# A change to a kernel

A Trainium2 kernel in Tile for eight cores. Each change is traced through the code before it is run; then its result is given, and at the end why.

## The inputs

From the reference program:

~~~python
kernel_name = 'mk_conv_seq_d2_conv_nhwc256_95fdbd'
~~~

The reference program's inputs, by name, type and shape, before any split over the cores:

~~~text
x: bfloat16 [4, 64, 256, 256]
L0_conv_z: bfloat16 [1, 256, 33]
L0_conv_Xw1: bfloat16 [33, 64]
L0_conv_Xb1: bfloat16 [64]
L0_conv_Xw2: bfloat16 [64, 64]
L0_conv_Xb2: bfloat16 [64]
L0_conv_Xw3: bfloat16 [64, 64]
L0_conv_Xb3: bfloat16 [64]
L0_conv_Xwo: bfloat16 [64, 64]
L0_conv_Xfreq: bfloat16 [1, 64]
L0_conv_Yw1: bfloat16 [33, 64]
L0_conv_Yb1: bfloat16 [64]
L0_conv_Yw2: bfloat16 [64, 64]
L0_conv_Yb2: bfloat16 [64]
L0_conv_Yw3: bfloat16 [64, 64]
L0_conv_Yb3: bfloat16 [64]
L0_conv_Ywo: bfloat16 [64, 64]
L0_conv_Yfreq: bfloat16 [1, 64]
L0_conv_bias: bfloat16 [64]
~~~

## The kernel

This version passes the check below.

~~~python
import math
import numpy as np
import ml_dtypes
import concourse.bass as bass
from concourse import mybir
from concourse.libnrt import PhysicalAddress, get_dma_mask_from_physical, logical_to_physical_core_id
BF = mybir.dt.bfloat16
F32 = mybir.dt.float32
ALU = mybir.AluOpType
ACT = mybir.ActivationFunctionType
POOL = mybir.EngineType.Pool
B, C, H, W = 4, 64, 256, 256
NCH = 8
NSAMP = -(-B * H * W // 9)
OFF = [4 * b % 9 for b in range(B)]
PW = 1160
IX = 136
MAGIC = 12582912.0
ROWS = 4096
def input_shard_spec():
    ax = ("core_a", "core_b", "hbm")
    return {
        "L0_conv_Xwo": (None, ax),
        "L0_conv_Ywo": (None, ax),
    }
def few(mask, n=4):
    bits = [i for i in range(32) if mask >> i & 1][:n]
    return sum(1 << i for i in bits)
def _decay_table():
    t = np.linspace(0.0, 1.0, 256).astype(np.float32)
    deltas = np.linspace(math.log(0.01) / 1.5, math.log(0.01) / 0.3, 64).astype(np.float32)
    d = np.exp(-t[None, :] * np.abs(deltas)[:, None]).astype(np.float32)
    tab = np.zeros((8, 16, 256), np.float32)
    for r in range(8):
        tab[r, 0:8] = d[8 * r:8 * r + 8] / 512.0
        tab[r, 8:16] = d[8 * r:8 * r + 8]
    return tab.reshape(128, 256)
def rev(ap, start, n):
    return bass.AP(ap.tensor, ap.offset + start, [list(ap.ap[0]), [-1, n]])
def kernel(tc, ins, outs):
    nc = tc.nc
    out = outs[0]
    x = ins["x"]
    L = lambda n: ins["L0_conv_" + n]
    dec_d = nc.inline_tensor(_decay_table(), name="decay_tab")
    idb_d = nc.inline_tensor(np.eye(128, dtype=np.float32).astype(ml_dtypes.bfloat16), name="ident_b")
    idf_np = np.zeros((128, 4, 64), np.float32)
    idf_np[0:64, 0] = idf_np[64:128, 0] = np.eye(64)
    idf_np[0:64, 1] = idf_np[0:64, 2] = 1.5 * np.eye(64)
    idf_np[0:64, 3] = 0.01 * np.eye(64)
    idf_d = nc.inline_tensor(idf_np.reshape(128, 256), name="ident_f")
    yd = [nc.dram_tensor(f"yd{b}", [NCH, H * W], BF) for b in range(B)]
    pid = nc.sync.partition_id()
    keep = tc.sbuf_pool(name="keep", bufs=1)
    keepp = keep.__enter__()
    X = [keepp.tile([128, ROWS], BF, name=f"X{b}") for b in range(B)]
    O = X
    Xr = [keepp.tile([128, ROWS], BF, name=f"Xr{b}") for b in range(B)]
    BD = keepp.tile([128, 128], BF, name="BD")
    BR = keepp.tile([128, 128], BF, name="BR")
    nb = keepp.tile([128, 1], F32, name="nb")
    psA = tc.psum_pool(name="psA", bufs=2)
    psa = psA.__enter__()
    convc = tc.sbuf_pool(name="conv", bufs=1)
    cp = convc.__enter__()
    xs = [cp.tile([128, NCH, 2, 256], BF, name=f"xs{b}") for b in range(B)]
    A = [cp.tile([128, 2, PW], BF, name=f"A{c}") for c in range(NCH)]
    TX = [cp.tile([128, 256], BF, name=f"TX{c}") for c in range(NCH)]
    TY = [cp.tile([128, 424], BF, name=f"TY{c}") for c in range(NCH)]
    XS = cp.tile([128, 9, NCH, 32], BF, name="XS")
    Cs = cp.tile([128, 8, NCH, 36], BF, name="Cs")
    Z = cp.tile([128, 9, NCH, 36], BF, name="Z")
    idx = cp.tile([128, 432], BF, name="idx")
    idb = idx[:, IX:IX + 128]
    bcol = cp.tile([128, 1], BF, name="bcol")
    bcolf = cp.tile([128, 1], F32, name="bcolf")
    idf = cp.tile([128, 4, 64], F32, name="idf")
    z_sb = cp.tile([128, 2, 33], BF, name="z_sb")
    zT = cp.tile([33, 256], F32, name="zT")
    W1b = cp.tile([33, 128], BF, name="W1b")
    W1 = cp.tile([33, 128], F32, name="W1")
    W23b = cp.tile([128, 2, 64], BF, name="W23b")
    WOb = cp.tile([128, 8], BF, name="WOb")
    W2 = cp.tile([128, 128], F32, name="W2")
    W3 = cp.tile([128, 128], F32, name="W3")
    WO = cp.tile([128, 16], F32, name="WO")
    brow = cp.tile([1, 3, 128], BF, name="brow")
    ones1 = cp.tile([1, 128], BF, name="ones1")
    browf = cp.tile([1, 3, 128], F32, name="browf")
    ones1f = cp.tile([1, 256], F32, name="ones1f")
    frow = cp.tile([1, 128], BF, name="frow")
    fqB = cp.tile([128, 128], F32, name="fqB")
    biasb = cp.tile([1, 8], BF, name="biasb")
    biasc = cp.tile([128, 8], F32, name="biasc")
    dec = cp.tile([16, 256], F32, name="dec")
    hrev = cp.tile([16, 512], BF, name="hrev")
    G = cp.tile([128, 65], F32, name="G")
    Gall = cp.tile([128, 8, 65], F32, name="Gall")
    ones64 = cp.tile([64, 128], F32, name="ones64")
    sched = tc.manual_schedule()
    sched.__enter__()
    sy, sc, gp = nc.sync, nc.scalar, nc.gpsimd
    zd = L("z") if len(L("z").shape) == 2 else L("z")[0]
    def load_x(b, h):
        src = x[b, bass.ds(pid * NCH + 4 * h, 4)].rearrange("c (k p) w -> p (c k) w", p=128)
        sy.dma_start(out=xs[b][:, 4 * h:4 * h + 4], in_=src)
    def load_rows(b):
        for q in range(2):
            src = x[b, :, bass.ds(pid * 32 + 16 * q, 16), :].rearrange("c r w -> c (r w)")
            sy.dma_start(out=Xr[b][64 * q:64 * q + 64, :], in_=src)
    nc.vector.memset(ones1[:], 1.0)
    nc.vector.memset(ones1f[:], 1.0)
    sc.dma_start(out=idb, in_=idb_d[:, :])
    sy.dma_start(out=z_sb[:], in_=zd.rearrange("(a p) e -> p a e", p=128))
    gp.dma_start(out=frow[0:1, 0:64], in_=L("Xfreq")[:, :])
    gp.dma_start(out=frow[0:1, 64:128], in_=L("Yfreq")[:, :])
    sc.dma_start(out=W1b[:, 0:64], in_=L("Xw1")[:, :])
    sy.dma_start(out=W1b[:, 64:128], in_=L("Yw1")[:, :])
    for k, n in enumerate("XY"):
        sc.dma_start(out=brow[0:1, 0, 64 * k:64 * k + 64], in_=L(f"{n}b1")[None, :])
    warm = cp.tile([1, 8], F32, name="warm")
    nc.scalar.activation(warm[:], ones1[0:1, 0:8], ACT.Sin)
    for l in range(1, 3):
        for k, n in enumerate("XY"):
            gp.dma_start(out=brow[0:1, l, 64 * k:64 * k + 64], in_=L(f"{n}b{l + 1}")[None, :])
    load_x(0, 0)
    for k, n in enumerate("XY"):
        sy.dma_start(out=W23b[64 * k:64 * k + 64, 0, :], in_=L(n + "w2")[:, :])
    load_x(1, 0)
    for k, n in enumerate("XY"):
        sy.dma_start(out=W23b[64 * k:64 * k + 64, 1, :], in_=L(n + "w3")[:, :])
    load_x(2, 0)
    for k, n in enumerate("XY"):
        sy.dma_start(out=WOb[64 * k:64 * k + 64, :], in_=L(n + "wo")[:, :])
    sy.dma_start(out=dec[:], in_=dec_d[bass.ds(pid * 16, 16), :])
    sy.dma_start(out=biasb[:], in_=L("bias")[bass.ds(pid * NCH, NCH)][None, :])
    load_x(3, 0)
    nc.vector.memset(W2[:], 0.0)
    nc.vector.memset(W3[:], 0.0)
    nc.vector.memset(WO[:], 0.0)
    gp.memset(idx[:, 0:IX], 0.0)
    gp.memset(idx[:, IX + 128:432], 0.0)
    gp.memset(hrev[:, 256:512], 0.0)
    gp.memset(XS[:, :, :, 29:32], 0.0)
    gp.memset(XS[:, 4:9, :, 0], 0.0)
    for c in range(NCH):
        gp.memset(TY[c][:, 0:8], 0.0)
        gp.memset(TY[c][:, 264:424], 0.0)
        for k in range(2):
            a = A[c][:, k, :]
            gp.memset(bass.AP(a.tensor, a.offset + 256, [list(a.ap[0]), [288, 4], [1, 40]]), 0.0)
    gp.memset(Z[:, 8, :, :], 1.0)
    gp.memset(ones64[:], 1.0)
    gp.memset(BD[:], 0.0)
    gp.memset(BR[:], 0.0)
    with tc.sbuf_pool(name="mlp", bufs=2) as mp:
        pz = psa.tile([33, 256], BF, name="pz", tag="m")
        for a in range(2):
            nc.tensor.transpose(pz[:, 128 * a:128 * a + 128], z_sb[:, a, :], idb)
        nc.vector.tensor_copy(zT[:], pz[:])
        pf = psa.tile([128, 128], F32, name="pf", tag="c")
        nc.tensor.matmul(pf[:], ones1[:], frow[:], start=True, stop=True)
        nc.vector.tensor_scalar(fqB[:], pf[:], 1.0 / (2.0 * math.pi), None, ALU.mult)
        nc.vector.tensor_tensor(W1[:], W1b[:], fqB[0:33, :], ALU.mult)
        pms = [psa.tile([128, 256], F32, name="pm", tag=t) for t in ("s1", "s2", "c")]
        def scaled_bias(l):
            nc.vector.tensor_tensor(browf[:, l, :], brow[:, l, :], fqB[0:1, :], ALU.mult)
            nc.tensor.matmul(pms[l][:], browf[0:1, l, :], ones1f[:], start=True, stop=False)
        scaled_bias(0)
        def widen(l):
            for k in range(2):
                p = slice(64 * k, 64 * k + 64)
                if l < 2:
                    nc.vector.tensor_tensor((W2, W3)[l][p, p], W23b[p, l, :], fqB[p, p], ALU.mult)
                else:
                    nc.vector.tensor_copy(WO[p, 8 * k:8 * k + 8], WOb[p, :])
        hprev = [zT[:, 0:128], zT[:, 128:256]]
        for l, Wl in enumerate((W1, W2, W3)):
            hn = []
            for f in range(2):
                nc.tensor.matmul(pms[l][:, 128 * f:128 * f + 128], Wl[:], hprev[f], start=False, stop=(f == 1))
            for f in range(2):
                pm = pms[l][:, 128 * f:128 * f + 128]
                t = mp.tile([128, 128], F32, name="t", tag=f"t{f}")
                nf = mp.tile([128, 128], F32, name="nf", tag=f"nf{f}")
                h = mp.tile([128, 128], F32, name="h", tag=f"h{f}")
                nc.vector.tensor_scalar(t[:], pm, MAGIC, None, ALU.add)
                nc.vector.scalar_tensor_tensor(nf[:], t[:], MAGIC, pm, ALU.subtract, ALU.subtract)
                nc.scalar.activation(h[:], nf[:], ACT.Sin, scale=-6.283185)
                hn.append(h[:])
            if l < 2:
                scaled_bias(l + 1)
            hprev = hn
            widen(l)
        po = psa.tile([16, 256], F32, name="po", tag="m")
        for f in range(2):
            nc.tensor.matmul(po[:, 128 * f:128 * f + 128], WO[:], hprev[f], start=True, stop=True)
        nc.vector.tensor_tensor(rev(hrev[:, :], 255, 256), po[:], dec[:], ALU.mult)
    def strip_src(row):
        s = hrev[row:row + 1, :]
        return bass.AP(s.tensor, s.offset, [list(s.ap[0]), [1, 128], [1, 256]])
    def strips(c):
        sy.dma_start(out=TX[c][:], in_=strip_src(c))
        gp.dma_start(out=TY[c][:, 8:264], in_=strip_src(8 + c))
    load_x(0, 1)
    strips(0)
    strips(1)
    for c in range(2, 5):
        load_x(c - 1, 1)
        strips(c)
    for c in range(5, NCH):
        strips(c)
    sc.dma_start(out=bcol[0:64, :], in_=L("bias")[:, None])
    sc.dma_start(out=bcol[64:128, :], in_=L("bias")[:, None])
    for b in range(B):
        load_rows(b)
    sc.dma_start(out=idf[:], in_=idf_d[:, :].rearrange("p (a s) -> p a s", a=4))
    pb = psa.tile([128, 8], F32, name="pb", tag="m")
    nc.tensor.matmul(pb[:], ones1[:], biasb[:], start=True, stop=True)
    nc.vector.tensor_copy(biasc[:], pb[:])
    gp.tensor_copy(bcolf[:], bcol[:])
    def sampled_x(h):
        for t in range(3):
            px = psa.tile([128, 3, 4, 32], F32, name="px", tag="c")
            for u in range(3):
                s = 3 * t + u
                i0 = 0 if s < 4 else 1
                for hc in range(2):
                    for b in range(B):
                        j = IX + (2 * s) % 9 - OFF[b] - 128 * hc
                        xv = xs[b][:, 4 * h, hc, :]
                        src = bass.AP(xv.tensor, xv.offset + s + 252 - 9 * i0, [list(xv.ap[0]), [512, 4], [-9, 29 - i0]])
                        nc.tensor.matmul(px[32 * b:32 * b + 32, u, :, i0:29], idx[:, j:j + 280:9], src, start=(hc == 0), stop=(hc == 1))
            bb = biasc[:, 4 * h:4 * h + 4]
            for s0, s1, i0 in ((3 * t, min(3 * t + 3, 4), 0), (max(3 * t, 4), 3 * t + 3, 1)):
                if s1 <= s0:
                    continue
                bv = bass.AP(bb.tensor, bb.offset, [list(bb.ap[0]), [0, s1 - s0], [1, 4], [0, 29 - i0]])
                nc.vector.tensor_tensor(XS[:, s0:s1, 4 * h:4 * h + 4, i0:29], px[:, s0 - 3 * t:s1 - 3 * t, :, i0:29], bv, ALU.mult)
    def stage1(c, b):
        p1 = psa.tile([128, 2, 256], F32, name="p1", tag=("s1", "s2")[b % 2])
        for wc in range(2):
            nc.tensor.matmul(p1[:, wc, :], xs[b][:, c, 0, 128 * wc:128 * wc + 128], rev(TX[c][:, :], 255, 256), start=True, stop=False)
            nc.tensor.matmul(p1[:, wc, 128:256], xs[b][:, c, 1, 128 * wc:128 * wc + 128], rev(TX[c][:, :], 255, 128), start=False, stop=True)
        o = 288 * b + OFF[b]
        if b % 2:
            nc.vector.tensor_copy(A[c][:, :, o:o + 256], p1[:])
        else:
            nc.scalar.copy(A[c][:, :, o:o + 256], p1[:])
    def sampled(c):
        pc = psa.tile([128, 8, 36], F32, name="pc", tag="c")
        for t in range(3):
            n = (16, 4)[t == 2]
            for k in range(3):
                for g in range(4):
                    s, m0 = (8, 32 * g) if t == 2 else (4 * t + g, 0)
                    r = (2 * s) % 9
                    if k < 2:
                        j = 8 + 3 - s + 128 * k
                        lhs = TY[c][:, j:j + 280:9]
                        av = A[c][:, k, :]
                        src = bass.AP(av.tensor, av.offset + r + 9 * m0, [list(av.ap[0]), [9 * n, 8], [9, n]])
                    else:
                        lhs = XS[:, s, c, :]
                        src = idx[:, IX + m0:IX + m0 + 8 * n].rearrange("p (d j) -> p d j", d=8)
                    nc.tensor.matmul(pc[32 * g:32 * g + 32, :, 16 * t:16 * t + n], lhs, src, start=(k == 0), stop=(k == 2))
        if c % 2:
            nc.vector.tensor_copy(Cs[:, :, c, :], pc[:])
        else:
            nc.scalar.copy(Cs[:, :, c, :], pc[:])
    sampled_x(0)
    pwm = psa.tile([128, 256], F32, name="pwm", tag="m")
    for _ in range(6):
        nc.tensor.matmul(pwm[:], idb, idx[:, 0:256], start=True, stop=True)
    for c in range(NCH):
        for b in range(B):
            stage1(c, b)
        if c == 3:
            sampled_x(1)
        if c % 2 == 0 and c > 0:
            sampled(c - 2)
            sampled(c - 1)
    sampled(NCH - 2)
    sampled(NCH - 1)
    nc.scalar.activation(warm[:], ones1[0:1, 0:8], ACT.Sqrt)
    images = iter([(b, c) for b in range(B) for c in range(NCH)])
    done = [0] * B
    sent = [False] * B
    pair = [None]
    def bulk(n=1, act=None):
        for _ in range(n):
            b, c = next(images)
            on_act = (c % 2 == 0) if act is None else act
            p2 = psa.tile([128, 2, 256], F32, name="p2", tag=("s1", "s2")[c % 2])
            o = 288 * b + OFF[b]
            for e in range(2):
                nc.tensor.matmul(p2[:, e, :], A[c][:, 0, o + 128 * e:o + 128 * e + 128], rev(TY[c][:, :], 8 + 255, 256), start=True, stop=False)
                nc.tensor.matmul(p2[:, e, 128:256], A[c][:, 1, o + 128 * e:o + 128 * e + 128], rev(TY[c][:, :], 8 + 255, 128), start=False, stop=True)
            if c % 2 == 0:
                pair[0] = yp.tile([128, 2, 2, 256], BF, name="y", tag="y")
            y = pair[0]
            (nc.scalar.copy if on_act else nc.vector.tensor_copy)(y[:, c % 2], p2[:])
            if c % 2:
                dst = yd[b][c - 1:c + 1].rearrange("c (e p w) -> p (c e) w", e=2, w=256)
                sy.dma_start(out=dst, in_=y[:].rearrange("p c e w -> p (c e) w"))
            done[b] += 1
    def apply(b):
        for k in range(8):
            pa = psa.tile([128, 512], F32, name="pa", tag=("s1", "s2")[k % 2])
            f = slice(512 * k, 512 * k + 512)
            nc.tensor.matmul(pa[:], BR[:], Xr[b][:, f], start=True, stop=False)
            nc.tensor.matmul(pa[:], BD[:], X[b][:, f], start=False, stop=True)
            o = O[b][:, 512 * k:512 * k + 512]
            if k % 2 == 0:
                nc.scalar.activation(o, pa[:], ACT.Identity, bias=nb[:])
            else:
                nc.vector.tensor_scalar(o, pa[:], nb[:], None, ALU.add)
    ov = out.rearrange("b c h w -> b c (h w)")
    def store_piece(r, b, tile, f0, f1):
        dst = ov[b, :, 2 * r * ROWS:2 * (r + 1) * ROWS].rearrange("c (q f) -> q c f", q=2)[:, :, f0:f1]
        sy.dma_start(out=dst, in_=tile[:, f0:f1])
    def store(b):
        for h in range(2):
            store_piece(0, b, O[b], 2048 * h, 2048 * h + 2048)
    yp_c = tc.sbuf_pool(name="yp", bufs=4)
    yp = yp_c.__enter__()
    np_c = tc.sbuf_pool(name="nsp", bufs=2)
    npl = np_c.__enter__()
    with tc.collective(replica_groups=[list(range(8))], shared_outs=[Z[:], Gall[:]] + [t[:] for t in X], sems=6) as cc:
        inc = cc.remote_dma_broadcast_einops(Z[:, 0:8], Cs[:], remote_sem=cc.sems[0], rearrange="R p S c j -> S p R c j")
        cc.wait_inc(cc.sems[0], inc, acquire=[Z[:]])
        def send_bulk(b):
            sent[b] = True
            i = cc.remote_dma_broadcast_einops(X[b][:], yd[b][:, :], remote_sem=cc.sems[2 + b], rearrange="R c (S q f) -> S (q R c) f", sizes={"q": 2, "f": ROWS})
            cc.wait_inc(cc.sems[2 + b], i, acquire=[X[b][:]])
        bulk(8)
        pg = psa.tile([128, 72], F32, name="pg", tag="c")
        for j in range(36):
            nc.tensor.matmul(pg[64 * (j % 2):64 * (j % 2) + 64, :], Z[:, 0:8, :, j].rearrange("p r c -> p (r c)"), Z[:, 0:9, :, j].rearrange("p r c -> p (r c)"), start=(j < 2), stop=(j >= 34))
        nc.scalar.copy(G[:], pg[:, 0:65])
        inc = cc.remote_dma_broadcast_einops(Gall[:], G[:], remote_sem=cc.sems[1], repeat="R p f -> S p R f")
        cc.wait_inc(cc.sems[1], inc, acquire=[Gall[:]])
        bulk(8)
        send_bulk(0)
        I64, I15, I15x2, I001 = idf[0:64, 0, :], idf[0:64, 1, :], idf[0:64, 1:3, :].rearrange("p a f -> p (a f)"), idf[0:64, 3, :]
        def fill(n=1):
            bulk(n, act=False)
            for b in range(1, B):
                if done[b] == 8 and not sent[b]:
                    send_bulk(b)
        def small(name, shape):
            return npl.tile(shape, F32, name=name, tag=name)
        def product(name, P, R, n=64):
            t = psa.tile([64, n], F32, name=name, tag="m")
            nc.tensor.matmul(t[:], I15, R, start=True, stop=False)
            nc.tensor.matmul(t[:], P, R, start=False, stop=True)
            return t
        gr = small("gr", [128, 65])
        nc.vector.tensor_reduce(gr[:], Gall[:].rearrange("p r f -> p f r"), mybir.AxisListType.X, ALU.add)
        pgs = psa.tile([64, 65], F32, name="pgs", tag="m")
        nc.tensor.matmul(pgs[:], idf[:, 0, :], gr[:], start=True, stop=True)
        cov = small("cov", [64, 64])
        nc.vector.scalar_tensor_tensor(cov[:], pgs[:, 0:64], 1.0 / NSAMP, I001, ALU.mult, ALU.add)
        Zc = small("Zc0", [64, 65])
        nc.scalar.mul(Zc[:, 64:65], pgs[:, 64:65], 1.0 / NSAMP)
        nc.scalar.copy(Zc[:, 0:64], I64)
        sq = small("sq", [64, 64])
        rss = small("rss", [64, 1])
        nc.vector.scalar_tensor_tensor(sq[:], cov[:], 1.0, cov[:], ALU.mult, ALU.mult, accum_out=rss[:])
        pc2 = psa.tile([64, 64], F32, name="pc2", tag="m")
        nc.tensor.matmul(pc2[:], cov[:], cov[:], start=True, stop=True)
        pn = psa.tile([128, 1], F32, name="pn", tag="c")
        nc.tensor.matmul(pn[:], ones64[:], rss[:], start=True, stop=True)
        nrm = small("nrm", [128, 2])
        inv = small("inv", [128, 2])
        C2 = small("C2", [64, 64])
        C3 = small("C3", [64, 64])
        nc.scalar.activation(nrm[:, 0:1], pn[:], ACT.Sqrt)
        nc.scalar.copy(C2[:], pc2[:])
        nc.vector.reciprocal(inv[:, 0:1], nrm[:, 0:1])
        pc3 = psa.tile([64, 64], F32, name="pc3", tag="m")
        nc.tensor.matmul(pc3[:], cov[:], C2[:], start=True, stop=True)
        a = inv[0:64, 0:1]
        ch = small("ch", [64, 64])
        nc.vector.tensor_scalar(ch[:], cov[:], -1.125, None, ALU.mult)
        P0 = small("P0", [64, 64])
        nc.vector.tensor_scalar(P0[:], cov[:], a, -0.5, ALU.mult, ALU.mult)
        nc.vector.tensor_scalar(C3[:], pc3[:], a, -0.125, ALU.mult, ALU.mult)
        nc.vector.scalar_tensor_tensor(C3[:], C2[:], 0.75, C3[:], ALU.mult, ALU.add)
        nc.vector.scalar_tensor_tensor(C3[:], C3[:], a, ch[:], ALU.mult, ALU.add)
        P = small("P1", [64, 64])
        nc.vector.tensor_scalar(P[:], C3[:], a, None, ALU.mult)
        fill(2)
        nc.scalar.activation(nrm[:, 1:2], nrm[:, 0:1], ACT.Sqrt)
        nc.vector.reciprocal(inv[:, 1:2], nrm[:, 1:2])
        pz0 = product("pz0", P0[:], Zc[:], 65)
        Zc = small("Zc1", [64, 65])
        nc.vector.tensor_copy(Zc[:], pz0[:])
        for it in range(1, 4):
            pS = product("pS", P[:], P[:])
            S = small(f"S{it}", [64, 64])
            nc.scalar.copy(S[:], pS[:])
            fill()
            pP = product("pP", P[:], S[:])
            Pn = small(f"P{it + 1}", [64, 2, 64])
            if it < 3:
                nc.scalar.copy(Pn[:, 0, :], pP[:])
            else:
                pv = pP[:]
                nc.scalar.copy(Pn[:], bass.AP(pv.tensor, pv.offset, [list(pv.ap[0]), [0, 2], [1, 64]]))
            pZ = product("pZ", P[:], Zc[:], 65)
            Zc = small(f"Zc{it + 1}", [64, 65])
            nc.vector.tensor_copy(Zc[:], pZ[:])
            if it < 3:
                fill()
            P = Pn[:, 0, :]
        pD = psa.tile([128, 65], F32, name="pD", tag="m")
        nc.tensor.matmul(pD[:], I15x2, Zc[:], start=True, stop=False)
        nc.tensor.matmul(pD[:], Pn[:].rearrange("p a f -> p (a f)"), Zc[:], start=False, stop=True)
        nc.vector.tensor_scalar(BD[0:64, 0:64], pD[0:64, 0:64], inv[0:64, 1:2], None, ALU.mult)
        nc.vector.tensor_scalar(BD[64:128, 64:128], pD[64:128, 0:64], inv[64:128, 1:2], None, ALU.mult)
        nc.scalar.mul(BR[0:64, 0:64], BD[0:64, 0:64], bcolf[0:64, :])
        nc.scalar.mul(BR[64:128, 64:128], BD[64:128, 64:128], bcolf[64:128, :])
        nc.vector.tensor_scalar(nb[:], pD[:, 64:65], inv[:, 1:2], -1.0, ALU.mult, ALU.mult)
        apply(0)
        with tc.If(pid == 0):
            store(0)
        for b in range(B):
            bulk(8 - done[b])
            if not sent[b]:
                send_bulk(b)
        apply(1)
    np_c.__exit__(None, None, None)
    yp_c.__exit__(None, None, None)
    convc.__exit__(None, None, None)
    apply(2)
    apply(3)
    with tc.If(pid == 0):
        for b in range(1, B):
            store(b)
    sched.__exit__(None, None, None)
    with tc.sbuf_pool(name="slots", bufs=1) as slp:
        slot = [[slp.tile([128, ROWS], BF, name=f"sl{k}_{b}") for b in range(B)] for k in range(4)]
        slot += [[nc.dram_tensor(f"sd{k}_{b}", [128, ROWS], BF) for b in range(B)] for k in range(3)]
        def gather(pairs):
            outs_ = [slot[k][b][:] for _, k in pairs for b in range(B)]
            with tc.collective(replica_groups=[list(range(8))], shared_outs=outs_, sems=len(outs_)) as g:
                for arm in tc.SwitchCoreId([POOL], n=256):
                    base = arm.logical - arm.logical % 8
                    rank = arm.logical % 8
                    phys = [logical_to_physical_core_id(base + r, arm.node_id_4, trn_type="TRN2") for r in range(8)]
                    dpa = PhysicalAddress.from_phys(phys[0])
                    mask = [few(get_dma_mask_from_physical(phys[r], phys[0]), 8) for r in range(8)]
                    mine = [k for r, k in pairs if r == rank]
                    for n_, (r, k) in enumerate(pairs):
                        if r != rank:
                            continue
                        for b in range(B):
                            g.remote_dma(slot[k][b][:], O[b][:], remote_sem=g.sems[n_ * B + b], pid=dpa.pnc, routing_id=dpa.rid, dma_engine_mask=mask[r])
                    if not mine:
                        g.wait_entry_barrier(synchronizes=[nb[:]])
                    if rank == 0:
                        for n_, (r, k) in enumerate(pairs):
                            for b in range(B):
                                g.wait_inc(g.sems[n_ * B + b], bin(mask[r]).count("1"), acquire=[slot[k][b][:]])
            with tc.If(pid == 0):
                near = [(r, k, b) for b in range(B) for r, k in pairs if r < 4]
                far = [(r, k, b) for b in range(B) for r, k in pairs if r >= 4]
                while near or far:
                    for group in (near, far):
                        if group:
                            r, k, b = group.pop(0)
                            store_piece(r, b, slot[k][b], 0, ROWS)
        gather([(1, 0), (2, 1), (3, 2), (4, 3), (5, 4), (6, 5), (7, 6)])
    psA.__exit__(None, None, None)
    keep.__exit__(None, None, None)
~~~

## The check

Each version is built for the chip and then run in the instruction-level simulator with its race detector on. The run must end, and the outputs must be finite and agree with the reference within bounds. A version can fail by a data race, a semaphore race, a deadlock, NaN or inf, wrong values, a read of memory that it has not written, or a refusal by the build. The simulator fills memory that was never written with NaN and refuses most reads of bytes that still belong to an earlier tile. Tile gives a tile its slot at its first write; tiles of one tag take their slots in the order in which the code first writes them, while other ready work may be reordered; a deadlock over slots is found when the kernel is built. The race detector takes semaphore waits and drains, with what follows from them, as order. Queue order serves between TensorE's matmuls and transposes, except in the row-tile case below; on another engine it does not order a compute instruction's write after an earlier compute instruction's read, whatever the distance. It also counts as data races, when nothing orders them, two engines on one PSUM bank and 32-partition quadrant, reads included; two matmuls from different row tiles of one tiling mode into one bank and quadrant; and two Pool instructions in which different Q7 cores both read or both write the same 16 partitions, the cores being counted from each operand's start partition. A wait on an engine's compute instruction covers its earlier compute instructions. Most reads of SBUF or PSUM bytes last written under another tensor's name are refused, padding included.

## Change 1, to the kernel above

~~~diff
--- before.py
+++ after.py
@@ -23,9 +23,6 @@
         "L0_conv_Xwo": (None, ax),
         "L0_conv_Ywo": (None, ax),
     }
-def few(mask, n=4):
-    bits = [i for i in range(32) if mask >> i & 1][:n]
-    return sum(1 << i for i in bits)
 def _decay_table():
     t = np.linspace(0.0, 1.0, 256).astype(np.float32)
     deltas = np.linspace(math.log(0.01) / 1.5, math.log(0.01) / 0.3, 64).astype(np.float32)
@@ -55,10 +52,13 @@
     keepp = keep.__enter__()
     X = [keepp.tile([128, ROWS], BF, name=f"X{b}") for b in range(B)]
     O = X
-    Xr = [keepp.tile([128, ROWS], BF, name=f"Xr{b}") for b in range(B)]
+    Xr = {b: keepp.tile([128, ROWS], BF, name=f"Xr{b}") for b in (2, 3)}
+    early = [keepp.tile([128, ROWS], BF, name=f"early{k}") for k in range(4)]
     BD = keepp.tile([128, 128], BF, name="BD")
     BR = keepp.tile([128, 128], BF, name="BR")
     nb = keepp.tile([128, 1], F32, name="nb")
+    flag = keepp.tile([1, 8], F32, name="flag")
+    flags = [keepp.tile([1, 8, 8], F32, name=f"flags{k}") for k in range(4)]
     psA = tc.psum_pool(name="psA", bufs=2)
     psa = psA.__enter__()
     convc = tc.sbuf_pool(name="conv", bufs=1)
@@ -75,18 +75,18 @@
     bcol = cp.tile([128, 1], BF, name="bcol")
     bcolf = cp.tile([128, 1], F32, name="bcolf")
     idf = cp.tile([128, 4, 64], F32, name="idf")
-    z_sb = cp.tile([128, 2, 33], BF, name="z_sb")
-    zT = cp.tile([33, 256], F32, name="zT")
-    W1b = cp.tile([33, 128], BF, name="W1b")
-    W1 = cp.tile([33, 128], F32, name="W1")
+    z_sb = cp.tile([128, 2, 34], BF, name="z_sb")
+    zT = cp.tile([34, 256], F32, name="zT")
+    W1b = cp.tile([34, 128], BF, name="W1b")
+    W1 = cp.tile([34, 128], F32, name="W1")
     W23b = cp.tile([128, 2, 64], BF, name="W23b")
     WOb = cp.tile([128, 8], BF, name="WOb")
     W2 = cp.tile([128, 128], F32, name="W2")
     W3 = cp.tile([128, 128], F32, name="W3")
     WO = cp.tile([128, 16], F32, name="WO")
-    brow = cp.tile([1, 3, 128], BF, name="brow")
+    brow = cp.tile([1, 2, 128], BF, name="brow")
     ones1 = cp.tile([1, 128], BF, name="ones1")
-    browf = cp.tile([1, 3, 128], F32, name="browf")
+    browf = cp.tile([1, 2, 128], F32, name="browf")
     ones1f = cp.tile([1, 256], F32, name="ones1f")
     frow = cp.tile([1, 128], BF, name="frow")
     fqB = cp.tile([128, 128], F32, name="fqB")
@@ -108,21 +108,29 @@
         for q in range(2):
             src = x[b, :, bass.ds(pid * 32 + 16 * q, 16), :].rearrange("c r w -> c (r w)")
             sy.dma_start(out=Xr[b][64 * q:64 * q + 64, :], in_=src)
+    wz = cp.tile([128, 256], BF, name="wz")
+    nc.vector.memset(wz[:], 0.0)
     nc.vector.memset(ones1[:], 1.0)
+    def keep_warm(n):
+        t = psa.tile([128, 256], F32, name="wt", tag="m")
+        for _ in range(n):
+            nc.tensor.matmul(t[:], wz[:, 0:128], wz[:], start=True, stop=True)
     nc.vector.memset(ones1f[:], 1.0)
+    nc.vector.memset(z_sb[:, :, 33], 1.0)
+    gp.memset(flag[:], 0.0)
     sc.dma_start(out=idb, in_=idb_d[:, :])
-    sy.dma_start(out=z_sb[:], in_=zd.rearrange("(a p) e -> p a e", p=128))
+    sy.dma_start(out=z_sb[:, :, 0:33], in_=zd.rearrange("(a p) e -> p a e", p=128))
     gp.dma_start(out=frow[0:1, 0:64], in_=L("Xfreq")[:, :])
     gp.dma_start(out=frow[0:1, 64:128], in_=L("Yfreq")[:, :])
-    sc.dma_start(out=W1b[:, 0:64], in_=L("Xw1")[:, :])
-    sy.dma_start(out=W1b[:, 64:128], in_=L("Yw1")[:, :])
+    sc.dma_start(out=W1b[0:33, 0:64], in_=L("Xw1")[:, :])
+    sy.dma_start(out=W1b[0:33, 64:128], in_=L("Yw1")[:, :])
     for k, n in enumerate("XY"):
-        sc.dma_start(out=brow[0:1, 0, 64 * k:64 * k + 64], in_=L(f"{n}b1")[None, :])
+        sc.dma_start(out=W1b[33:34, 64 * k:64 * k + 64], in_=L(f"{n}b1")[None, :])
     warm = cp.tile([1, 8], F32, name="warm")
     nc.scalar.activation(warm[:], ones1[0:1, 0:8], ACT.Sin)
     for l in range(1, 3):
         for k, n in enumerate("XY"):
-            gp.dma_start(out=brow[0:1, l, 64 * k:64 * k + 64], in_=L(f"{n}b{l + 1}")[None, :])
+            gp.dma_start(out=brow[0:1, l - 1, 64 * k:64 * k + 64], in_=L(f"{n}b{l + 1}")[None, :])
     load_x(0, 0)
     for k, n in enumerate("XY"):
         sy.dma_start(out=W23b[64 * k:64 * k + 64, 0, :], in_=L(n + "w2")[:, :])
@@ -154,19 +162,20 @@
     gp.memset(BD[:], 0.0)
     gp.memset(BR[:], 0.0)
     with tc.sbuf_pool(name="mlp", bufs=2) as mp:
-        pz = psa.tile([33, 256], BF, name="pz", tag="m")
+        keep_warm(10)
+        pz = psa.tile([34, 256], BF, name="pz", tag="m")
         for a in range(2):
             nc.tensor.transpose(pz[:, 128 * a:128 * a + 128], z_sb[:, a, :], idb)
         nc.vector.tensor_copy(zT[:], pz[:])
         pf = psa.tile([128, 128], F32, name="pf", tag="c")
         nc.tensor.matmul(pf[:], ones1[:], frow[:], start=True, stop=True)
         nc.vector.tensor_scalar(fqB[:], pf[:], 1.0 / (2.0 * math.pi), None, ALU.mult)
-        nc.vector.tensor_tensor(W1[:], W1b[:], fqB[0:33, :], ALU.mult)
+        nc.vector.tensor_tensor(W1[:], W1b[:], fqB[0:34, :], ALU.mult)
         pms = [psa.tile([128, 256], F32, name="pm", tag=t) for t in ("s1", "s2", "c")]
-        def scaled_bias(l):
-            nc.vector.tensor_tensor(browf[:, l, :], brow[:, l, :], fqB[0:1, :], ALU.mult)
-            nc.tensor.matmul(pms[l][:], browf[0:1, l, :], ones1f[:], start=True, stop=False)
-        scaled_bias(0)
+        fb = fqB[0:1, :]
+        fv = bass.AP(fb.tensor, fb.offset, [list(fb.ap[0]), [0, 2], [1, 128]])
+        nc.vector.tensor_tensor(browf[:], brow[:], fv, ALU.mult)
+        keep_warm(4)
         def widen(l):
             for k in range(2):
                 p = slice(64 * k, 64 * k + 64)
@@ -178,7 +187,7 @@
         for l, Wl in enumerate((W1, W2, W3)):
             hn = []
             for f in range(2):
-                nc.tensor.matmul(pms[l][:, 128 * f:128 * f + 128], Wl[:], hprev[f], start=False, stop=(f == 1))
+                nc.tensor.matmul(pms[l][:, 128 * f:128 * f + 128], Wl[:], hprev[f], start=(l == 0), stop=(l == 0 or f == 1))
             for f in range(2):
                 pm = pms[l][:, 128 * f:128 * f + 128]
                 t = mp.tile([128, 128], F32, name="t", tag=f"t{f}")
@@ -189,7 +198,8 @@
                 nc.scalar.activation(h[:], nf[:], ACT.Sin, scale=-6.283185)
                 hn.append(h[:])
             if l < 2:
-                scaled_bias(l + 1)
+                nc.tensor.matmul(pms[l + 1][:], browf[0:1, l, :], ones1f[:], start=True, stop=False)
+            keep_warm(3 + 3 * (l == 2))
             hprev = hn
             widen(l)
         po = psa.tile([16, 256], F32, name="po", tag="m")
@@ -210,11 +220,11 @@
         strips(c)
     for c in range(5, NCH):
         strips(c)
-    sc.dma_start(out=bcol[0:64, :], in_=L("bias")[:, None])
-    sc.dma_start(out=bcol[64:128, :], in_=L("bias")[:, None])
-    for b in range(B):
+    sy.dma_start(out=bcol[0:64, :], in_=L("bias")[:, None])
+    sy.dma_start(out=bcol[64:128, :], in_=L("bias")[:, None])
+    for b in (2, 3):
         load_rows(b)
-    sc.dma_start(out=idf[:], in_=idf_d[:, :].rearrange("p (a s) -> p a s", a=4))
+    sy.dma_start(out=idf[:], in_=idf_d[:, :].rearrange("p (a s) -> p a s", a=4))
     pb = psa.tile([128, 8], F32, name="pb", tag="m")
     nc.tensor.matmul(pb[:], ones1[:], biasb[:], start=True, stop=True)
     nc.vector.tensor_copy(biasc[:], pb[:])
@@ -269,9 +279,7 @@
         else:
             nc.scalar.copy(Cs[:, :, c, :], pc[:])
     sampled_x(0)
-    pwm = psa.tile([128, 256], F32, name="pwm", tag="m")
-    for _ in range(6):
-        nc.tensor.matmul(pwm[:], idb, idx[:, 0:256], start=True, stop=True)
+    keep_warm(6)
     for c in range(NCH):
         for b in range(B):
             stage1(c, b)
@@ -283,33 +291,38 @@
     sampled(NCH - 2)
     sampled(NCH - 1)
     nc.scalar.activation(warm[:], ones1[0:1, 0:8], ACT.Sqrt)
-    images = iter([(b, c) for b in range(B) for c in range(NCH)])
-    done = [0] * B
-    sent = [False] * B
-    pair = [None]
-    def bulk(n=1, act=None):
-        for _ in range(n):
-            b, c = next(images)
-            on_act = (c % 2 == 0) if act is None else act
-            p2 = psa.tile([128, 2, 256], F32, name="p2", tag=("s1", "s2")[c % 2])
-            o = 288 * b + OFF[b]
-            for e in range(2):
-                nc.tensor.matmul(p2[:, e, :], A[c][:, 0, o + 128 * e:o + 128 * e + 128], rev(TY[c][:, :], 8 + 255, 256), start=True, stop=False)
-                nc.tensor.matmul(p2[:, e, 128:256], A[c][:, 1, o + 128 * e:o + 128 * e + 128], rev(TY[c][:, :], 8 + 255, 128), start=False, stop=True)
-            if c % 2 == 0:
-                pair[0] = yp.tile([128, 2, 2, 256], BF, name="y", tag="y")
-            y = pair[0]
-            (nc.scalar.copy if on_act else nc.vector.tensor_copy)(y[:, c % 2], p2[:])
-            if c % 2:
-                dst = yd[b][c - 1:c + 1].rearrange("c (e p w) -> p (c e) w", e=2, w=256)
-                sy.dma_start(out=dst, in_=y[:].rearrange("p c e w -> p (c e) w"))
-            done[b] += 1
+    todo = {b: list(range(NCH)) for b in range(B)}
+    pair = {}
+    def image(b, act, queue):
+        c = todo[b].pop(0)
+        count[0] += 1
+        p2 = psa.tile([128, 2, 256], F32, name="p2", tag=("s1", "s2")[count[0] % 2])
+        o = 288 * b + OFF[b]
+        for e in range(2):
+            nc.tensor.matmul(p2[:, e, :], A[c][:, 0, o + 128 * e:o + 128 * e + 128], rev(TY[c][:, :], 8 + 255, 256), start=True, stop=False)
+            nc.tensor.matmul(p2[:, e, 128:256], A[c][:, 1, o + 128 * e:o + 128 * e + 128], rev(TY[c][:, :], 8 + 255, 128), start=False, stop=True)
+        if c % 2 == 0:
+            pair[b] = yp.tile([128, 2, 2, 256], BF, name="y", tag="y")
+        y = pair[b]
+        if b < 2:
+            nc.vector.scalar_tensor_tensor(y[:, c % 2], xs[b][:, c], biasc[:, c:c + 1], p2[:], ALU.mult, ALU.add)
+        else:
+            (nc.scalar.copy if act else nc.vector.tensor_copy)(y[:, c % 2], p2[:])
+        if c % 2:
+            dst = yd[b][c - 1:c + 1].rearrange("c (e p w) -> p (c e) w", e=2, w=256)
+            queue.dma_start(out=dst, in_=y[:].rearrange("p c e w -> p (c e) w"))
+    count = [0]
+    def on_dve(queue=sy):
+        image(0 if todo[0] else 1, False, queue)
+    def on_act(queue=sy):
+        image(2 if todo[2] else 3, True, queue)
     def apply(b):
         for k in range(8):
             pa = psa.tile([128, 512], F32, name="pa", tag=("s1", "s2")[k % 2])
             f = slice(512 * k, 512 * k + 512)
-            nc.tensor.matmul(pa[:], BR[:], Xr[b][:, f], start=True, stop=False)
-            nc.tensor.matmul(pa[:], BD[:], X[b][:, f], start=False, stop=True)
+            if b >= 2:
+                nc.tensor.matmul(pa[:], BR[:], Xr[b][:, f], start=True, stop=False)
+            nc.tensor.matmul(pa[:], BD[:], X[b][:, f], start=(b < 2), stop=True)
             o = O[b][:, 512 * k:512 * k + 512]
             if k % 2 == 0:
                 nc.scalar.activation(o, pa[:], ACT.Identity, bias=nb[:])
@@ -322,32 +335,46 @@
     def store(b):
         for h in range(2):
             store_piece(0, b, O[b], 2048 * h, 2048 * h + 2048)
-    yp_c = tc.sbuf_pool(name="yp", bufs=4)
+    yp_c = tc.sbuf_pool(name="yp", bufs=5)
     yp = yp_c.__enter__()
-    np_c = tc.sbuf_pool(name="nsp", bufs=2)
+    np_c = tc.sbuf_pool(name="nsp", bufs=1)
     npl = np_c.__enter__()
-    with tc.collective(replica_groups=[list(range(8))], shared_outs=[Z[:], Gall[:]] + [t[:] for t in X], sems=6) as cc:
+    with tc.collective(replica_groups=[list(range(8))], shared_outs=[Z[:], Gall[:], X[0][:], X[1][:]], sems=4) as cc:
         inc = cc.remote_dma_broadcast_einops(Z[:, 0:8], Cs[:], remote_sem=cc.sems[0], rearrange="R p S c j -> S p R c j")
         cc.wait_inc(cc.sems[0], inc, acquire=[Z[:]])
-        def send_bulk(b):
-            sent[b] = True
-            i = cc.remote_dma_broadcast_einops(X[b][:], yd[b][:, :], remote_sem=cc.sems[2 + b], rearrange="R c (S q f) -> S (q R c) f", sizes={"q": 2, "f": ROWS})
-            cc.wait_inc(cc.sems[2 + b], i, acquire=[X[b][:]])
-        bulk(8)
+        def send_bulk(h, b, sem):
+            i = h.remote_dma_broadcast_einops(X[b][:], yd[b][:, :], remote_sem=sem, rearrange="R c (S q f) -> S (q R c) f", sizes={"q": 2, "f": ROWS})
+            h.wait_inc(sem, i, acquire=[X[b][:]])
+        for _ in range(4):
+            on_dve()
+            on_act()
         pg = psa.tile([128, 72], F32, name="pg", tag="c")
         for j in range(36):
             nc.tensor.matmul(pg[64 * (j % 2):64 * (j % 2) + 64, :], Z[:, 0:8, :, j].rearrange("p r c -> p (r c)"), Z[:, 0:9, :, j].rearrange("p r c -> p (r c)"), start=(j < 2), stop=(j >= 34))
         nc.scalar.copy(G[:], pg[:, 0:65])
         inc = cc.remote_dma_broadcast_einops(Gall[:], G[:], remote_sem=cc.sems[1], repeat="R p f -> S p R f")
         cc.wait_inc(cc.sems[1], inc, acquire=[Gall[:]])
-        bulk(8)
-        send_bulk(0)
+        on_act()
+        on_dve()
+        on_act()
+        on_dve()
+        gr = npl.tile([128, 65], F32, name="gr", tag="gr")
+        nc.vector.tensor_reduce(gr[:], Gall[:].rearrange("p r f -> p f r"), mybir.AxisListType.X, ALU.add)
+        on_act()
+        on_act()
+        keep_warm(6)
         I64, I15, I15x2, I001 = idf[0:64, 0, :], idf[0:64, 1, :], idf[0:64, 1:3, :].rearrange("p a f -> p (a f)"), idf[0:64, 3, :]
         def fill(n=1):
-            bulk(n, act=False)
-            for b in range(1, B):
-                if done[b] == 8 and not sent[b]:
-                    send_bulk(b)
+            for _ in range(n):
+                if todo[0] or todo[1]:
+                    first = bool(todo[0])
+                    on_dve()
+                    if first and not todo[0]:
+                        send_bulk(cc, 0, cc.sems[2])
+                    if not todo[1]:
+                        send_bulk(cc, 1, cc.sems[3])
+                else:
+                    on_act()
         def small(name, shape):
             return npl.tile(shape, F32, name=name, tag=name)
         def product(name, P, R, n=64):
@@ -355,10 +382,9 @@
             nc.tensor.matmul(t[:], I15, R, start=True, stop=False)
             nc.tensor.matmul(t[:], P, R, start=False, stop=True)
             return t
-        gr = small("gr", [128, 65])
-        nc.vector.tensor_reduce(gr[:], Gall[:].rearrange("p r f -> p f r"), mybir.AxisListType.X, ALU.add)
         pgs = psa.tile([64, 65], F32, name="pgs", tag="m")
         nc.tensor.matmul(pgs[:], idf[:, 0, :], gr[:], start=True, stop=True)
+        keep_warm(4)
         cov = small("cov", [64, 64])
         nc.vector.scalar_tensor_tensor(cov[:], pgs[:, 0:64], 1.0 / NSAMP, I001, ALU.mult, ALU.add)
         Zc = small("Zc0", [64, 65])
@@ -371,6 +397,7 @@
         nc.tensor.matmul(pc2[:], cov[:], cov[:], start=True, stop=True)
         pn = psa.tile([128, 1], F32, name="pn", tag="c")
         nc.tensor.matmul(pn[:], ones64[:], rss[:], start=True, stop=True)
+        keep_warm(5)
         nrm = small("nrm", [128, 2])
         inv = small("inv", [128, 2])
         C2 = small("C2", [64, 64])
@@ -393,6 +420,10 @@
         fill(2)
         nc.scalar.activation(nrm[:, 1:2], nrm[:, 0:1], ACT.Sqrt)
         nc.vector.reciprocal(inv[:, 1:2], nrm[:, 1:2])
+        ib = small("ib", [128, 1])
+        ninv = small("ninv", [128, 1])
+        nc.vector.tensor_tensor(ib[:], inv[:, 1:2], bcolf[:], ALU.mult)
+        nc.vector.tensor_scalar(ninv[:], inv[:, 1:2], -1.0, None, ALU.mult)
         pz0 = product("pz0", P0[:], Zc[:], 65)
         Zc = small("Zc1", [64, 65])
         nc.vector.tensor_copy(Zc[:], pz0[:])
@@ -402,75 +433,91 @@
             nc.scalar.copy(S[:], pS[:])
             fill()
             pP = product("pP", P[:], S[:])
-            Pn = small(f"P{it + 1}", [64, 2, 64])
-            if it < 3:
-                nc.scalar.copy(Pn[:, 0, :], pP[:])
-            else:
-                pv = pP[:]
-                nc.scalar.copy(Pn[:], bass.AP(pv.tensor, pv.offset, [list(pv.ap[0]), [0, 2], [1, 64]]))
+            Pn = small(f"P{it + 1}", [64, 64])
+            nc.scalar.copy(Pn[:], pP[:])
             pZ = product("pZ", P[:], Zc[:], 65)
             Zc = small(f"Zc{it + 1}", [64, 65])
             nc.vector.tensor_copy(Zc[:], pZ[:])
             if it < 3:
                 fill()
-            P = Pn[:, 0, :]
-        pD = psa.tile([128, 65], F32, name="pD", tag="m")
-        nc.tensor.matmul(pD[:], I15x2, Zc[:], start=True, stop=False)
-        nc.tensor.matmul(pD[:], Pn[:].rearrange("p a f -> p (a f)"), Zc[:], start=False, stop=True)
-        nc.vector.tensor_scalar(BD[0:64, 0:64], pD[0:64, 0:64], inv[0:64, 1:2], None, ALU.mult)
-        nc.vector.tensor_scalar(BD[64:128, 64:128], pD[64:128, 0:64], inv[64:128, 1:2], None, ALU.mult)
-        nc.scalar.mul(BR[0:64, 0:64], BD[0:64, 0:64], bcolf[0:64, :])
-        nc.scalar.mul(BR[64:128, 64:128], BD[64:128, 64:128], bcolf[64:128, :])
-        nc.vector.tensor_scalar(nb[:], pD[:, 64:65], inv[:, 1:2], -1.0, ALU.mult, ALU.mult)
-        apply(0)
+            P = Pn
+        halves = []
+        for h in range(2):
+            p = slice(64 * h, 64 * h + 64)
+            pD = psa.tile([128, 65], F32, name="pD", tag="m")
+            nc.tensor.matmul(pD[p, :], I15, Zc[:], start=True, stop=False)
+            nc.tensor.matmul(pD[p, :], P[:], Zc[:], start=False, stop=True)
+            halves.append((p, pD))
+        (p, q), (pD, qD) = [[h[i] for h in halves] for i in range(2)]
+        nc.vector.tensor_scalar(BD[p, p], pD[p, 0:64], inv[p, 1:2], None, ALU.mult)
+        nc.scalar.mul(BD[q, q], qD[q, 0:64], inv[q, 1:2])
+        nc.vector.tensor_scalar(nb[p, :], pD[p, 64:65], inv[p, 1:2], -1.0, ALU.mult, ALU.mult)
+        nc.scalar.mul(nb[q, :], qD[q, 64:65], ninv[q, :])
+        nc.vector.tensor_scalar(BR[p, p], pD[p, 0:64], ib[p, :], None, ALU.mult)
+        nc.scalar.mul(BR[q, q], qD[q, 0:64], ib[q, :])
+    groups = [list(range(8))]
+    def gather(k, moves):
+        tiles = [t[:] for _, _, t in moves]
+        with tc.collective(replica_groups=groups, shared_outs=tiles + [flags[k][:]], sems=len(tiles) + 1) as g:
+            for arm in tc.SwitchCoreId([POOL], n=256):
+                base = arm.logical - arm.logical % 8
+                rank = arm.logical % 8
+                phys = [logical_to_physical_core_id(base + r, arm.node_id_4, trn_type="TRN2") for r in range(8)]
+                dpa = PhysicalAddress.from_phys(phys[0])
+                mask = [get_dma_mask_from_physical(phys[r], phys[0]) for r in range(8)]
+                sends = 0
+                for n_, (r, b, t) in enumerate(moves):
+                    if r == rank:
+                        g.remote_dma(t[:], O[b][:], remote_sem=g.sems[n_], pid=dpa.pnc, routing_id=dpa.rid, dma_engine_mask=mask[r])
+                        sends += 1
+                if not sends:
+                    g.wait_entry_barrier(synchronizes=[nb[:]])
+                if rank == 0:
+                    for n_, (r, b, t) in enumerate(moves):
+                        g.wait_inc(g.sems[n_], bin(mask[r]).count("1"), acquire=[t[:]])
+            i = g.remote_dma_broadcast_einops(flags[k][:], flag[:], remote_sem=g.sems[len(tiles)], repeat="R p f -> S p R f")
+            g.wait_inc(g.sems[len(tiles)], i, acquire=[flags[k][:]])
+    def store_all(moves):
         with tc.If(pid == 0):
-            store(0)
-        for b in range(B):
-            bulk(8 - done[b])
-            if not sent[b]:
-                send_bulk(b)
-        apply(1)
+            for r, b, t in moves:
+                store_piece(r, b, t, 0, ROWS)
+    apply(0)
+    with tc.If(pid == 0):
+        store(0)
+    apply(1)
+    with tc.If(pid == 0):
+        store(1)
+    while todo[2] or todo[3]:
+        on_act(sc)
+        if todo[3]:
+            image(3 if not todo[2] else 2, False, sc)
+    sched.__exit__(None, None, None)
+    g0 = [(r, 0, early[r - 1]) for r in range(1, 5)]
+    gather(0, g0)
+    store_all(g0)
+    with tc.collective(replica_groups=groups, shared_outs=[X[2][:], X[3][:]], sems=2) as cc:
+        send_bulk(cc, 2, cc.sems[0])
+        send_bulk(cc, 3, cc.sems[1])
     np_c.__exit__(None, None, None)
     yp_c.__exit__(None, None, None)
     convc.__exit__(None, None, None)
-    apply(2)
-    apply(3)
-    with tc.If(pid == 0):
-        for b in range(1, B):
-            store(b)
-    sched.__exit__(None, None, None)
     with tc.sbuf_pool(name="slots", bufs=1) as slp:
-        slot = [[slp.tile([128, ROWS], BF, name=f"sl{k}_{b}") for b in range(B)] for k in range(4)]
-        slot += [[nc.dram_tensor(f"sd{k}_{b}", [128, ROWS], BF) for b in range(B)] for k in range(3)]
-        def gather(pairs):
-            outs_ = [slot[k][b][:] for _, k in pairs for b in range(B)]
-            with tc.collective(replica_groups=[list(range(8))], shared_outs=outs_, sems=len(outs_)) as g:
-                for arm in tc.SwitchCoreId([POOL], n=256):
-                    base = arm.logical - arm.logical % 8
-                    rank = arm.logical % 8
-                    phys = [logical_to_physical_core_id(base + r, arm.node_id_4, trn_type="TRN2") for r in range(8)]
-                    dpa = PhysicalAddress.from_phys(phys[0])
-                    mask = [few(get_dma_mask_from_physical(phys[r], phys[0]), 8) for r in range(8)]
-                    mine = [k for r, k in pairs if r == rank]
-                    for n_, (r, k) in enumerate(pairs):
-                        if r != rank:
-                            continue
-                        for b in range(B):
-                            g.remote_dma(slot[k][b][:], O[b][:], remote_sem=g.sems[n_ * B + b], pid=dpa.pnc, routing_id=dpa.rid, dma_engine_mask=mask[r])
-                    if not mine:
-                        g.wait_entry_barrier(synchronizes=[nb[:]])
-                    if rank == 0:
-                        for n_, (r, k) in enumerate(pairs):
-                            for b in range(B):
-                                g.wait_inc(g.sems[n_ * B + b], bin(mask[r]).count("1"), acquire=[slot[k][b][:]])
-            with tc.If(pid == 0):
-                near = [(r, k, b) for b in range(B) for r, k in pairs if r < 4]
-                far = [(r, k, b) for b in range(B) for r, k in pairs if r >= 4]
-                while near or far:
-                    for group in (near, far):
-                        if group:
-                            r, k, b = group.pop(0)
-                            store_piece(r, b, slot[k][b], 0, ROWS)
-        gather([(1, 0), (2, 1), (3, 2), (4, 3), (5, 4), (6, 5), (7, 6)])
+        slot = [slp.tile([128, ROWS], BF, name=f"slot{k}") for k in range(13)]
+        g1 = [(r, 0, slot[r - 5]) for r in range(5, 8)] + [(r, 1, slot[r + 2]) for r in range(1, 8)]
+        gather(1, g1)
+        apply(2)
+        apply(3)
+        store_all(g1[0:3])
+        with tc.If(pid == 0):
+            store(2)
+        store_all(g1[3:10])
+        with tc.If(pid == 0):
+            store(3)
+        g2 = [(r, 2, early[r - 1] if r < 5 else slot[r + 5]) for r in range(1, 8)]
+        gather(2, g2)
+        store_all(g2)
+        g3 = [(r, 3, slot[r - 1]) for r in range(1, 8)]
+        gather(3, g3)
+        store_all(g3)
     psA.__exit__(None, None, None)
     keep.__exit__(None, None, None)
~~~

### Trace

1. Hunks in order.
 - `few` is removed.
 - The keep pool has `Xr` only for b = 2, 3, plus `early` (4 × 8 KiB), `flag` and `flags`.
 - - The conv pool has `z_sb` with 34 columns, 34-row `zT`, `W1b`, `W1`, and two-layer `brow`, `browf`.
 - - `wz` is new, and the new `keep_warm` uses tag "m". The first-layer bias moves into row 33 of `W1b`.
 - The MLP has new start/stop flags and one `browf` multiply.
 - `bcol` and `idf` load on sync.
 - `bulk` becomes `image`, `on_dve`, `on_act`. `apply` skips `BR` for b < 2.
 - `yp` has 5 buffers and `nsp` 1. The first collective shares `Z`, `Gall`, `X[0]`, `X[1]` with 4 semaphores. `fill` now sends b = 0 and 1.
 - `pD` becomes two half tiles, with `ib` and `ninv`.
 - The tail has a finishing loop, four gathers with flag broadcasts, a collective for X[2], X[3], and 13 slots.

2. SBUF space, with tiles rounded to 32 bytes.
 - Keep: 10 × 8192 + 256 + 256 + 32 + 32 + 1024 = 83,520.
 - Conv: xs 32,768, A 37,120, TX 4096, TY 6912, XS 4608, Cs 4608, Z 5184, and about 14,400 of small tiles including `wz` 512, making 109,696.
 - `yp`: 5 × 2048 = 10,240. `nsp`: about 5216.
 - The sum is 208,672 of the about 208 KiB usable (the Trainium skill's SBUF page gives 224 − 16 KiB). It fits by about 4,200.
 - Later: 83,520 + 13 × 8192 = 190,016, which also fits.

3. Is row 33 fully written before it is read? `nc.vector.memset(z_sb[:, :, 33], 1.0)` writes the ones column, and the DMA fills `[:, :, 0:33]`, so the bytes are disjoint. `W1b[33:34]` gets both 64-column halves from `Xb1` and `Yb1`. `W1` multiplies by `fqB[0:34]`, whose rows are all equal, so the product carries bias × freq. Transposing `z_sb[:, a, :]` gives 34 rows in `pz`. The operands are complete.

4. MLP flags. At l = 0 the two halves are `start=True, stop=True` on columns 0:128 and 128:256. The second start clears bits, not data (the skill's PSUM page), and the first half accumulates no more. For l = 1, 2 the bias matmul from `browf[0:1, l - 1]` (in code `browf[0:1, l, :]` at the previous l) starts over 256 columns, then both halves add. `brow[0:1, l - 1]` matches that index. Values agree.

5. Does `keep_warm` starve tag "m"? Two slots exist. In the MLP, `wt` and `pz` share them; after `pgs`, `wt` takes the other slot and `pc2` takes one that is free, that of `pgs` being free after `cov` and `Zc0` read it, both traced earlier. `wt` has no reader and frees when its matmuls end. No cycle forms.

6. Fused bias in `image`: `scalar_tensor_tensor(y, xs[b][:, c], biasc[:, c:c+1], p2, mult, add)`. `xs` holds row 128k + p in `[p, c, k, w]`; `p2[p, e, w]` holds row 128e + p. The shapes are both [128, 2, 256], with one PSUM input, which VectorE may take. For b < 2 this replaces the `BR` matmul over `Xr`.

7. Half tiles: `pD[p, :]` and the second tile sit in separate banks, so DVE reading one and ACT the other do not collide. `ib` = inv × bias per partition gives the same `BR` as before. `ninv` and `inv` cover 128 partitions. Each operand is written first.

8. Does every image of every b get computed and sent? For b = 2, `on_act` runs 4 times in the first loop, twice interleaved, and twice after `gr`: 8, all of b = 2. For b = 3 the finishing loop `while todo[2] or todo[3]` takes two per trip, four trips: 8. Both are sent in the later collective.

9. For b = 0 and 1 the callers are `on_dve` and `fill`. `on_dve` runs 4 times in the first loop, then twice: 6 images of b = 0. The calls of `fill`:
 - `fill(2)`: images 7 and 8 of b = 0. At the second, `first and not todo[0]` holds, so `send_bulk(cc, 0, cc.sems[2])` is issued.
 - it = 1: `fill()` after S and again under `if it < 3`, so b = 1 has c = 0, 1.
 - it = 2: two more, c = 2, 3.
 - it = 3: one, c = 4. The `if it < 3` call is skipped.
 The total is 6 + 7 = 13, not 16. `todo[1]` still holds [5, 6, 7].

10. Can some other line finish b = 1? The removed block was `for b in range(B): bulk(8 - done[b])` with `if not sent[b]: send_bulk(b)`; that was what completed the remainder, since the old 16 + 7 fills reached only 23 of 32. Its replacement, `while todo[2] or todo[3]`, names neither `todo[0]` nor `todo[1]`, and inside it `image` gets only 2 or 3. `send_bulk(cc, 1, cc.sems[3])` stands only under `if not todo[1]` in `fill`, which is never true. So `cc.sems[3]` is never incremented or waited on, and X[1] receives nothing on any core.

11. Who reads X[1]? `apply(1)` runs unconditionally: `nc.tensor.matmul(pa[:], BD[:], X[b][:, f], start=(b < 2), stop=True)`, for k = 0 columns 0:512, k = 4 columns 2048:2560, k = 7 columns 3584:4096. No earlier line writes X[1]; the only other write is the output copy into O[1] = X[1], after the matmul of that k. The listing in `shared_outs` names X[1] but moves no bytes. The first matmul of `apply(1)` therefore reads bytes never written, on every core and schedule. If such a read were let through, the NaN fill would reach `pa` and O[1].

12. Remaining places, briefly. `early` and the slots are filled by `remote_dma` with a `wait_inc` by mask popcount on rank 0, before the stores. `early` is reused in g2 after `store_all(g0)`, and slots 0 to 6 in g3 after the stores of g1, each with a new collective naming them in `shared_outs`. Core 0's entry into the collective is the line that would order these. How the builder sets that order is not printed, and nothing here comes before step 11.

13. Weighing: space, PSUM tags and MLP values hold. One fault is certain and independent of schedule: three images of b = 1 are left over, its broadcast is never issued, and `apply(1)` reads X[1] unwritten. The forecast is a refused read of unwritten memory; NaN in the output, or a refusal at build, is a lesser possibility for the same cause.

Verdict before the run: it reads memory that it has not written, or goes out of bounds (chance of passing: 4 in 100).

### Result

The version read memory that it had not written, or went out of bounds.

~~~text
concourse.bass_interp.WorkerFailure: Worker process crashed during simulation: 1 (exit code 1), 2 (exit code 1), 3 (exit code 1), 4 (exit code 1), 5 (exit code 1), 6 (exit code 1), 7 (exit code 1), 8 (exit code 1)
Worker 1 raised RuntimeError: Attempt to read data for sbuf tensor X1_100 (id: 7) accessed memory that's uninitialized
(The other workers' errors are in this exception's `raised`, and on stderr.)
~~~

## Trying a fix

Steps 9 to 11 found it. The message names `X1_100`, the X[1] that `apply(1)` reads; workers 1 to 8 crashed. A repair must finish images 5, 6 and 7 of b = 1 and send them before `apply(1)`; `fill` already does both inside `cc`, so a loop there suffices.

~~~diff
--- before.py
+++ after.py
@@ -456,4 +456,6 @@
         nc.vector.tensor_scalar(BR[p, p], pD[p, 0:64], ib[p, :], None, ALU.mult)
         nc.scalar.mul(BR[q, q], qD[q, 0:64], ib[q, :])
+        while todo[1]:
+            fill()
     groups = [list(range(8))]
     def gather(k, moves):
~~~

Three more calls of `fill` empty `todo[1]`; the last issues the broadcast on `cc.sems[3]` exactly once, and `apply(1)` then waits for its count. Image 5 completes the open pair, 6 and 7 form another, so the five `y` buffers suffice, and no space is added. The risk lies in what the crash hid: the later gathers, their flag broadcasts and the reuse of `early` and the slots have not yet been shown to run clean. Chance of passing: 77 in 100.

The patched version passed the check.

The run confirms that the broadcast of b = 1 was what was missing and that the later gathers, which the crash had kept from completing, pass too; the patched version was not run on a chip. The patch cures the fault and undoes no line of the change. It puts three more VectorE images and a send before `apply(0)` in the code. More calls of `on_dve` before `gr` would not do by themselves: the second would empty `todo[0]` outside `fill`, so `first` would never hold there and b = 0 would never be sent; a send of b = 0 would have to be added with them.

## Why change 1 failed

The rule that decides the case is the check's own: a plain matmul's read of memory that the version has not written is refused. Naming X[1] in `shared_outs` moves no bytes, and `apply(1)` reads it unconditionally. The kernel before the change also had `apply(1)`, but there the two calls of `bulk(8)` finished b = 0 and 1, and `fill` sent b = 1 first; `bulk(8 - done[b])` and `if not sent[b]` finished and sent what was left. A chip (not run) would be harmed: by the code, `apply(1)` would transform leftover SBUF bytes into output.

The trace in hindsight. Step 7 overstates one point: the old `BR` was made from the already bf16 `BD`, the new one from `pD`, so the two agree only up to rounding. Steps 9 to 11 hold and decided the case. Recounted and right: 23 of 32 images in the old code, a space sum of 208,672 bytes with about 4,200 spare, and slots 0 to 6 reused in g3. The message settles the doubt in step 13: the read was refused in simulation, with no NaN reported and no refusal by the build. Step 12 rests on unprinted collective entry order, as it says; the patched version keeps those gathers and passed.

To carry over. When a catch-all loop that finishes and sends every item is replaced by fixed calls plus fillers, count the calls per item against the items, and check that each conditional send is reached before the unconditional reader of its buffer.
